# Routed-expert combine of the last batch in the second FFN layer: work split between VectorE and the ScalarE/GpSimd path, with scaling of batch 1 moved earlier

A Trainium2 kernel in raw Bass, reviewed for correctness before it was run.

## The reference

~~~python
import numpy as np
import jax
import jax.numpy as jnp
def _softmax(x, axis=-1):
    return jax.nn.softmax(x, axis=axis)
def _gelu(x):
    return jax.nn.gelu(x, approximate=True)
def _silu(x):
    return jax.nn.silu(x)
def _sigmoid(x):
    return jax.nn.sigmoid(x)
def _layernorm(x, axis=-1, eps=1e-05):
    m = jnp.mean(x, axis=axis, keepdims=True)
    v = jnp.var(x, axis=axis, keepdims=True)
    return (x - m) / jnp.sqrt(v + eps)
def _scatter_add(tgt, idx, src, axis=0):
    return tgt.at[idx].add(src)
def _segment_sum(src, seg, n):
    return jax.ops.segment_sum(src, seg, n)
kernel_name = 'mk_hybrid_d1_jaxref_r4_32e7fc'
def setup_inputs(seed: int=0):
    np.random.seed(seed)
    _w = jnp.asarray
    def _L0_attn_a_setup():
        import jax, jax.numpy as jnp
        import numpy as np
        B, S, D = (2, 512, 512)
        H, DH = (16, 128)
        key = jax.random.key(seed)
        k1, k2, k3 = jax.random.split(key, 3)
        x = jax.random.normal(k1, (B, S, D), dtype=jnp.float32)
        w_in = jax.random.normal(k2, (3 * H * DH, D), dtype=jnp.float32) * (1.0 / np.sqrt(D))
        w_out = jax.random.normal(k3, (D, H * DH), dtype=jnp.float32) * (1.0 / np.sqrt(H * DH))
        return {'x': x, 'w_in': w_in, 'w_out': w_out}
    _L0_attn_a_in = _L0_attn_a_setup()
    def _L0_attn_b_setup():
        import jax, jax.numpy as jnp
        import numpy as np
        B, S, D = (2, 512, 512)
        H = 16
        Q_LORA, KV_LORA = (384, 128)
        ROPE_DIM, NOPE_DIM, V_DIM = (64, 64, 128)
        Q_HEAD_DIM = NOPE_DIM + ROPE_DIM
        ROPE_THETA, ROPE_RATIO = (10000.0, 1.0)
        def _rope_tables(seq_len):
            half = ROPE_DIM // 2
            inv_freq = ROPE_RATIO / ROPE_THETA ** (jnp.arange(half, dtype=jnp.float32) * 2.0 / ROPE_DIM)
            freqs = jnp.arange(seq_len, dtype=jnp.float32)[:, None] * inv_freq[None, :]
            return (jnp.cos(freqs), jnp.sin(freqs))
        def _apply_rope(x, cos, sin):
            x_even = x[..., 0::2]
            x_odd = x[..., 1::2]
            r_even = x_even * cos - x_odd * sin
            r_odd = x_odd * cos + x_even * sin
            return jnp.stack([r_even, r_odd], axis=-1).reshape(x.shape)
        key = jax.random.key(seed)
        ks = jax.random.split(key, 6)
        std = 0.02
        return {'hidden_states': jax.random.normal(ks[0], (B, S, D), jnp.float32), 'Wqa': jax.random.normal(ks[1], (D, Q_LORA), jnp.float32) * std, 'Wqb': jax.random.normal(ks[2], (Q_LORA, H * Q_HEAD_DIM), jnp.float32) * std, 'Wkva': jax.random.normal(ks[3], (D, KV_LORA + ROPE_DIM), jnp.float32) * std, 'Wkvb': jax.random.normal(ks[4], (KV_LORA, H * (NOPE_DIM + V_DIM)), jnp.float32) * std, 'Wo': jax.random.normal(ks[5], (H * V_DIM, D), jnp.float32) * std}
    _L0_attn_b_in = _L0_attn_b_setup()
    def _L0_ffn_setup():
        import jax, jax.numpy as jnp
        import numpy as np
        K = 2
        def gelu(v):
            return jax.nn.gelu(v, approximate=False)
        key = jax.random.key(seed)
        ks = jax.random.split(key, 10)
        B, S, D, H, E = (4, 512, 512, 256, 8)
        SH = 2 * H
        u = lambda k_, shape, b: jax.random.uniform(k_, shape, jnp.float32, -b, b)
        return {'x': jax.random.normal(ks[0], (B, S, D), jnp.float32), 'gate_w': u(ks[1], (D, E), 1.0 / D), 'w1': u(ks[2], (E, D, H), 1.0 / D), 'b1': u(ks[3], (E, H), 1.0 / np.sqrt(D)), 'w2': u(ks[4], (E, H, D), 1.0 / H), 'b2': u(ks[5], (E, D), 1.0 / np.sqrt(H)), 'shared_w1': u(ks[6], (D, SH), 1.0 / D), 'shared_b1': u(ks[7], (SH,), 1.0 / np.sqrt(D)), 'shared_w2': u(ks[8], (SH, D), 1.0 / SH), 'shared_b2': u(ks[9], (D,), 1.0 / np.sqrt(SH))}
    _L0_ffn_in = _L0_ffn_setup()
    _d = {'L0_attn_a_x': _L0_attn_a_in['x'], 'L0_attn_a_w_in': _L0_attn_a_in['w_in'], 'L0_attn_a_w_out': _L0_attn_a_in['w_out'], 'L0_attn_b_Wqa': _L0_attn_b_in['Wqa'], 'L0_attn_b_Wqb': _L0_attn_b_in['Wqb'], 'L0_attn_b_Wkva': _L0_attn_b_in['Wkva'], 'L0_attn_b_Wkvb': _L0_attn_b_in['Wkvb'], 'L0_attn_b_Wo': _L0_attn_b_in['Wo'], 'L0_ffn_gate_w': _L0_ffn_in['gate_w'], 'L0_ffn_w1': _L0_ffn_in['w1'], 'L0_ffn_b1': _L0_ffn_in['b1'], 'L0_ffn_w2': _L0_ffn_in['w2'], 'L0_ffn_b2': _L0_ffn_in['b2'], 'L0_ffn_shared_w1': _L0_ffn_in['shared_w1'], 'L0_ffn_shared_b1': _L0_ffn_in['shared_b1'], 'L0_ffn_shared_w2': _L0_ffn_in['shared_w2'], 'L0_ffn_shared_b2': _L0_ffn_in['shared_b2']}
    _x0 = _d['L0_attn_a_x']
    _d['L0_attn_a_x'] = jax.random.normal(jax.random.fold_in(jax.random.key(seed), 1), (4, 512, 512), dtype=_x0.dtype)
    del _x0
    return _d
def reference(L0_attn_a_x, L0_attn_a_w_in, L0_attn_a_w_out, L0_attn_b_Wqa, L0_attn_b_Wqb, L0_attn_b_Wkva, L0_attn_b_Wkvb, L0_attn_b_Wo, L0_ffn_gate_w, L0_ffn_w1, L0_ffn_b1, L0_ffn_w2, L0_ffn_b2, L0_ffn_shared_w1, L0_ffn_shared_b1, L0_ffn_shared_w2, L0_ffn_shared_b2):
    def _L0_attn_a_ref(x, w_in, w_out):
        import jax, jax.numpy as jnp
        import numpy as np
        B, S, D = (2, 512, 512)
        H, DH = (16, 128)
        b, s, _ = x.shape
        projected = jnp.einsum('bsd,ed->bse', x, w_in)
        projected = projected.reshape(b, s, H, 3 * DH)
        q, k, v = jnp.split(projected, 3, axis=-1)
        scores = jnp.einsum('bqhd,bkhd->bhqk', q, k) * (1.0 / np.sqrt(DH))
        causal_mask = jnp.tril(jnp.ones((s, s), dtype=bool))
        scores = jnp.where(causal_mask, scores, jnp.float32(-jnp.inf))
        attn = jax.nn.softmax(scores, axis=-1)
        out = jnp.einsum('bhqk,bkhd->bqhd', attn, v)
        out = out.reshape(b, s, H * DH)
        return jnp.einsum('bse,de->bsd', out, w_out)
    def _L0_attn_b_ref(hidden_states, Wqa, Wqb, Wkva, Wkvb, Wo):
        import jax, jax.numpy as jnp
        import numpy as np
        B, S, D = (2, 512, 512)
        H = 16
        Q_LORA, KV_LORA = (384, 128)
        ROPE_DIM, NOPE_DIM, V_DIM = (64, 64, 128)
        Q_HEAD_DIM = NOPE_DIM + ROPE_DIM
        ROPE_THETA, ROPE_RATIO = (10000.0, 1.0)
        def _rope_tables(seq_len):
            half = ROPE_DIM // 2
            inv_freq = ROPE_RATIO / ROPE_THETA ** (jnp.arange(half, dtype=jnp.float32) * 2.0 / ROPE_DIM)
            freqs = jnp.arange(seq_len, dtype=jnp.float32)[:, None] * inv_freq[None, :]
            return (jnp.cos(freqs), jnp.sin(freqs))
        def _apply_rope(x, cos, sin):
            x_even = x[..., 0::2]
            x_odd = x[..., 1::2]
            r_even = x_even * cos - x_odd * sin
            r_odd = x_odd * cos + x_even * sin
            return jnp.stack([r_even, r_odd], axis=-1).reshape(x.shape)
        b, s, _ = hidden_states.shape
        scale = Q_HEAD_DIM ** (-0.5)
        q_latent = hidden_states @ Wqa
        q = (q_latent @ Wqb).reshape(b, s, H, Q_HEAD_DIM)
        q = jnp.transpose(q, (0, 2, 1, 3))
        q_nope, q_pe = (q[..., :NOPE_DIM], q[..., NOPE_DIM:])
        kv_comp = hidden_states @ Wkva
        c_kv, k_pe = (kv_comp[..., :KV_LORA], kv_comp[..., KV_LORA:])
        cos, sin = _rope_tables(s)
        q_pe = _apply_rope(q_pe, cos, sin)
        k_pe = _apply_rope(k_pe, cos, sin)
        kv = (c_kv @ Wkvb).reshape(b, s, H, NOPE_DIM + V_DIM)
        kv = jnp.transpose(kv, (0, 2, 1, 3))
        k_nope, v = (kv[..., :NOPE_DIM], kv[..., NOPE_DIM:])
        k_pe_b = jnp.broadcast_to(k_pe[:, None], (b, H, s, ROPE_DIM))
        q_full = jnp.concatenate([q_nope, q_pe], axis=-1)
        k_full = jnp.concatenate([k_nope, k_pe_b], axis=-1)
        scores = jnp.einsum('bhqd,bhkd->bhqk', q_full, k_full) * scale
        causal = jnp.tril(jnp.ones((s, s), dtype=bool))
        scores = jnp.where(causal[None, None], scores, jnp.finfo(scores.dtype).min)
        probs = jax.nn.softmax(scores, axis=-1)
        attn = jnp.einsum('bhqk,bhkd->bhqd', probs, v)
        out = jnp.transpose(attn, (0, 2, 1, 3)).reshape(b, s, H * V_DIM)
        return out @ Wo
    def _L0_ffn_ref(x, gate_w, w1, b1, w2, b2, shared_w1, shared_b1, shared_w2, shared_b2):
        import jax, jax.numpy as jnp
        import numpy as np
        K = 2
        def gelu(v):
            return jax.nn.gelu(v, approximate=False)
        B, S, D = x.shape
        E = gate_w.shape[1]
        xf = x.reshape(-1, D)
        logits = xf @ gate_w
        top_logits, top_idx = jax.lax.top_k(logits, K)
        top_gates = jax.nn.softmax(top_logits, axis=-1)
        gates = jnp.sum(jax.nn.one_hot(top_idx, E, dtype=xf.dtype) * top_gates[..., None], axis=1)
        h = gelu(jnp.einsum('nd,edh->neh', xf, w1) + b1)
        out_e = jnp.einsum('neh,ehd->ned', h, w2) + b2
        routed = jnp.einsum('ne,ned->nd', gates, out_e)
        shared = gelu(xf @ shared_w1 + shared_b1) @ shared_w2 + shared_b2
        return (routed + shared).reshape(B, S, D)
    x = L0_attn_a_x
    x = x + _L0_attn_a_ref(_layernorm(x, axis=-1), L0_attn_a_w_in, L0_attn_a_w_out)
    x = x + _L0_ffn_ref(_layernorm(x, axis=-1), L0_ffn_gate_w, L0_ffn_w1, L0_ffn_b1, L0_ffn_w2, L0_ffn_b2, L0_ffn_shared_w1, L0_ffn_shared_b1, L0_ffn_shared_w2, L0_ffn_shared_b2)
    x = x + _L0_attn_b_ref(_layernorm(x, axis=-1), L0_attn_b_Wqa, L0_attn_b_Wqb, L0_attn_b_Wkva, L0_attn_b_Wkvb, L0_attn_b_Wo)
    x = x + _L0_ffn_ref(_layernorm(x, axis=-1), L0_ffn_gate_w, L0_ffn_w1, L0_ffn_b1, L0_ffn_w2, L0_ffn_b2, L0_ffn_shared_w1, L0_ffn_shared_b1, L0_ffn_shared_w2, L0_ffn_shared_b2)
    return x
_drawn_inputs = setup_inputs
def setup_inputs(seed=0):
    import zlib
    import numpy as np
    out = dict(_drawn_inputs(seed))
    spreads = {}
    factors = {'L0_attn_b_Wqa': 8.0,
     'L0_attn_b_Wqb': 8.0,
     'L0_attn_b_Wkva': 3.727,
     'L0_attn_b_Wkvb': 3.785,
     'L0_attn_b_Wo': 3.716,
     'L0_ffn_w1': 8.0,
     'L0_ffn_b1': 8.0,
     'L0_ffn_w2': 8.0,
     'L0_ffn_shared_w1': 8.0,
     'L0_ffn_shared_b1': 8.0,
     'L0_ffn_shared_w2': 8.0}
    for name, (base, spread) in spreads.items():
        noise = np.random.default_rng([zlib.crc32(name.encode()), seed]).standard_normal(out[name].shape)
        drawn = base * np.exp(spread * noise) if base else spread * noise
        out[name] = jnp.asarray(drawn.astype(out[name].dtype))
    for name, factor in factors.items():
        out[name] = (out[name] * factor).astype(out[name].dtype)
    return out
~~~

## The kernel before

This version passed the check below.

Parts that the change does not touch are left out, as marked.

~~~python
from contextlib import ExitStack
import numpy as np
import concourse.bass as bass
from concourse import mybir
F32 = mybir.dt.float32
F32R = mybir.dt.float32r
BF16 = mybir.dt.bfloat16
I32 = mybir.dt.int32
U32 = mybir.dt.uint32
ALU = mybir.AluOpType
ACT = mybir.ActivationFunctionType
AX = mybir.AxisListType
P = 128
D = 512
KD = D // P
B = 4
S = 512
NT = S // P
H = 16
DH = 128
HALF = 64
QUARTER = 32
KQ = 3
E = 8
SHARED = 2
TOKENS = B * NT
CAP = B * S
TILES = B * S * 2 // P + E - 1
BLOCKS = E * (CAP // P) + 16
PIECES = 24
ROW = D + 16
STARTS = [0, 2 * NT, 3 * NT, TOKENS]
GROUPS = len(STARTS) - 1
GT = 2 * NT
WCOLS = 2 * (1024 + 1024)
SLOT = WCOLS + 264
HF = 256
KH = HF // P
SCALE = float(DH) ** -0.5
EPS = 1e-5
BIG = 1.0e30
FLT_MAX = 3.0e38
HI, LO = 0, 1
PT_MOV = [(0, 0, 512), (512, 128, 384), (1152, 256, 256), (896, 256, 256)]
PT_ZERO = 896
PT_COLS = 1408
S_AT = [0, 128, 384, 768]
S_COLS = 1280
# ... lines 49 to 64 left out
CONSTS = 7
# ... lines 66 to 79 left out
COUNT_SET = 9
# ... lines 81 to 144 left out
OPEN = -1
# ... lines 146 to 179 left out
def attend_tensor(nc, pe, m, a, mla, input_ready, first=nothing, after=nothing):
# ... lines 181 to 270 left out
    def combine(s, h):
# ... lines 272 to 274 left out
        product(nc, m.bank[3][:, :], m.w[HI][:, 576:576 + DH], m.w[LO][:, 576:576 + DH],
                m.w[HI][:, 1024:1536], m.w[LO][:, 1024:1536], True, True).then_inc(a.combined, 1)
    def step(h, odd, b, n1, n2, new=True, hook=nothing):
        s = 4 * h + b
# ... lines 279 to 324 left out
def split_weights(nc, act, m, a, mla, h, part, again, free=nothing):
# ... lines 326 to 335 left out
    if mla and part == 2:
        act.wait_ge(a.wo_loaded, 16 * h + 16)
        if again:
            act.wait_ge(a.combined, h)
        nc.scalar.activation(m.w[HI][:, dst[0]:dst[1]], m.wo_raw[:, 0:D], ACT.Copy).then_inc(a.w_hi, 1)
    else:
        nc.scalar.activation(m.w[HI][:, dst[0]:dst[1]], m.w_raw[:, src[0]:src[1]], ACT.Copy).then_inc(a.w_hi, 1)
def attend_scalar(nc, act, m, a, mla, free, first=nothing, mid=nothing, after=nothing, prepare=nothing):
# ... lines 344 to 370 left out
    def step(h, odd, b, n1, new=True, mid=None, hook=nothing):
# ... lines 372 to 398 left out
        if new:
            act.wait_ge(a.proj_done, proj * s + 2)
            if mla:
                nc.scalar.activation(m.xT[HI][0:HALF, b, KQ, :], m.bank[4][0:HALF, :], ACT.Copy).then_inc(a.k_hi, 1)
                if b == 0:
                    act.wait_ge(a.combined, h + 1)
                    if n1:
                        act.wait_ge(a.y_done, 16 * h - 8)
# ... lines 407 to 619 left out
PAIRS = H // 2
PAIR_PARTS = ((0, 512), (896, 1536), (512, 896), (896, 1536))
# ... lines 622 to 632 left out
def mla_tensor(nc, pe, m, a, input_ready, after=nothing):
# ... lines 634 to 687 left out
    def combine(s, p, odd):
# ... lines 689 to 691 left out
        product(nc, m.bank[3][:, :], m.w[HI][:, 896:1024], m.w[LO][:, 896:1024],
                m.w[HI][:, 1024:1536], m.w[LO][:, 1024:1536], True, True).then_inc(a.combined, 1)
    def step(p, b, odd, n1, n2, new=True):
        s = 8 * p + 2 * b + odd
# ... lines 696 to 726 left out
def split_pair(nc, act, m, a, p, part, free=nothing):
# ... lines 728 to 735 left out
    if part == 1 and not first_pair(p):
        act.wait_ge(a.combined, 2 * p)
    if part == 2:
        ge(act, a.proj_done, 8 * p)
    if part == 3:
        act.wait_ge(a.wo_loaded, 16 * p + 16)
        act.wait_ge(a.combined, 2 * p + 1)
    at = slice(*PAIR_PARTS[part])
    nc.scalar.activation(m.w[HI][:, at], pair_raw(m, part), ACT.Copy).then_inc(a.w_hi, 1)
# ... lines 745 to 749 left out
def mla_scalar(nc, act, m, a, free, mid=nothing, after=nothing):
# ... lines 751 to 760 left out
    def step(p, b, odd, n1, new=True, mid=None):
# ... lines 762 to 777 left out
        if new:
# ... lines 779 to 787 left out
            if b == 0:
                act.wait_ge(a.combined, 2 * p + odd + 1)
                if first_pair(p):
                    free(1)
# ... lines 792 to 957 left out
SMALL = 16 * 5
# ... lines 959 to 970 left out
LATENT_BANK = [0, 1, 2, 5, 6]
# ... lines 972 to 998 left out
def latent_scalar(nc, act, m, l, rt, first, scale, then):
    for b in range(B):
# ... lines 1001 to 1012 left out
        if b == 0:
            act.wait_ge(rt.combined, 4 * NT)
        nc.scalar.activation(m.ctok[:, b, :], m.bank[7][:, :], ACT.Copy).then_inc(l.tok_out, 1)
        act.wait_ge(l.rope_added, b + 1)
# ... lines 1017 to 1019 left out
def latent_vector(nc, dve, m, l, first, begin):
# ... lines 1021 to 1026 left out
    for b in range(B):
# ... lines 1028 to 1037 left out
        if b < B - 1:
            rotary(b)
def latent_gpsimd(nc, pool, m, l, a, sum_up, then, combined):
    for b in range(B):
        if b == 1:
            pool.wait_ge(l.rope_lo, b)
            sum_up(B - 1)
        if b == B - 1:
            pool.wait_ge(l.rope_lo, b)
            then()
            combined()
        pool.wait_ge(l.rope_out, b + 1)
        if b:
# ... lines 1051 to 1058 left out
READ = 2
RANKED = 6
PICKED = 14
PLACED = 20
CHAIN = 20
# ... lines 1064 to 1126 left out
RAMP = slice(0, E)
REGION = slice(E, 2 * E)
STEPS16 = slice(2 * E, 2 * E + 16)
COUNT = slice(2 * E + 16, 2 * E + 16 + TILES)
TOKEN = slice(COUNT.stop, COUNT.stop + TOKENS)
PAD = slice(TOKEN.stop, TOKEN.stop + 2)
PADS = slice(PAD.stop, PAD.stop + TILES)
TABLE = PADS.stop
E_AT, R_AT, END_AT = 0, TILES, 2 * TILES
# ... lines 1136 to 1161 left out
TABLES = 12
TABLES_OUT = 3
Y_BANK = [2, 5, 6, 7]
HQ_SLOT = [0, 1, 0, 1, 0, 0, 1, 0]
HQ_BEFORE = [None, None, 0, 1, 2, 4, 3, 5]
T_BANK = [3, 4]
H_BANK = [2, 7]
OUT_BANK = [5, 6]
RING = 6
Y_RING = 3
# ... lines 1172 to 1317 left out
    logits(2)
    down(0, (2, 3), placed=1)
    turn_logits(2)
    pe.wait_ge(f.gelu_done, KH * (s0 + 2))
    norm_tile(3, 0)
    norm_tile(3, 1)
    down(1, (0, 1))
    norm_tile(3, 2)
    norm_tile(3, 3)
    down(1, (2, 3))
    ready(3)
    logits(3)
    up(2, 2, 0)
    turn_logits(3)
    rank(1)
    up(2, 2, 1)
    up(3, 3, 0)
    pe.wait_ge(g.placed, GROUPS * L + 2)
    rank(2)
    up(3, 3, 1)
    down(2, (0, 1, 2, 3), placed=3)
    up(B, 0, 0)
    up(B, 0, 1)
    down(3, (0, 1, 2, 3))
    turn(0)
    turn(1)
    down(B, (0, 1))
    pe.wait_ge(rt.tables_out, TABLES_OUT * (L + 1))
    input_for(0)
    before, slot, coming = None, slot_for(expert_of(0)), None
    for i in range(TILES):
        route_up(i, slot)
        if i + 2 < TILES:
            turn(i + 2)
        if i:
            expert = route_down(i - 1, before, i + 1 < TILES)
        else:
            down(B, (2, 3))
            expert = expert_of(1)
            input_for(1)
        if i + 1 < TILES:
            coming = slot_for(expert)
        turn_hidden(i)
        before, slot = slot, coming
    up(B + 1, 1, 0)
    route_down(TILES - 1, before)
    up(B + 1, 1, 1)
    up(B + 2, 2, 0)
    up(B + 2, 2, 1)
    pe.wait_ge(rt.y_out, i0 + TILES)
    down(B + 1, (0, 1, 2, 3))
    up(B + 3, 3, 0)
    up(B + 3, 3, 1)
    down(B + 2, (0, 1, 2, 3))
    down(B + 3, (0, 1))
    tail(0, (0, 1))
    down(B + 3, (2,))
    tail(0, (2,))
    down(B + 3, (3,))
    tail(0, (3,))
def ffn_scalar(nc, act, m, n, f, g, rt, a, L, xs_d, root=nothing, tail=nothing):
    r, s0 = 2 * L + 1, 2 * B * L
    i0 = TILES * L
    def hidden(v, j):
        s, slot = s0 + v, HQ_SLOT[v]
        act.wait_ge(f.up_done, KH * s + j + 1)
        ge(act, f.h_lo, KH * s - KH + j + 1)
        if v == B + 1 and j == 0:
            act.wait_ge(rt.h_turned, i0 + TILES)
        nc.scalar.activation(m.hid[:, j, :], m.bank[j][:, :], ACT.Gelu,
                             bias=m.b1[:, v // B, j:j + 1]).then_inc(f.gelu_done, 1)
        act.wait_ge(f.gelu_done, KH * s + j + 1)
        if j == 0 and HQ_BEFORE[v] is not None:
            act.wait_ge(f.y_done, NT * (s0 + HQ_BEFORE[v] + 1))
        if j == 0 and v == B + 2:
            for i in range(TILES - Y_RING, TILES):
                act.wait_ge(rt.y_stored[i % Y_RING], ring_count(Y_RING, L, i))
        nc.scalar.activation(m.hq[HI][:, slot, j, :], m.hid[:, j, :], ACT.Copy).then_inc(f.h_hi, 1)
    def norm_tile(b, t):
        norm_tile_scalar(nc, act, m, n, r, b, t)
    def logits(b):
        act.wait_ge(g.lt_done, B * L + b + 1)
        ge(act, g.logits_done, B * L + b - 1)
        nc.scalar.activation(m.lt[b % 2], m.bank[3][0:2 * E, :], ACT.Copy).then_inc(g.lt_out, 1)
    def tag(q):
        act.wait_ge(g.chain, CHAIN * (GROUPS * L + q) + RANKED)
        n, at = group(q)
        first = STARTS[q] % GT
        nc.scalar.activation(m.rows[q > 0][:, first:first + n, D:ROW], m.meta[:, at, :], ACT.Copy).then_inc(g.tagged, 1)
    def input_hi(i):
        act.wait_ge(rt.turned, i0 + i + 1)
        ge(act, rt.up_done, i0 + i - 1)
        nc.scalar.activation(m.xsT[HI][i % 2], m.bank[T_BANK[i % 2]][:, :], ACT.Copy).then_inc(rt.xs_hi, 1)
    def load(i):
        act.wait_ge(rt.turned, i0 + i - RING + 1)
        act.wait_ge(rt.marked, 2 * (i0 + i - RING + 1))
        block = act.value_load(m.tab[0:1, R_AT + i:R_AT + i + 1], min_val=0, max_val=BLOCKS - 1)
        load_rows(act, m, rt, xs_d, i, block)
    def gelu(i):
        act.wait_ge(rt.biased, i0 + i + 1)
        nc.scalar.activation(m.hs[:, i % 2, :], m.hs[:, i % 2, :], ACT.Gelu).then_inc(rt.gelu_done, 1)
    def hidden_hi(i):
        act.wait_ge(rt.h_turned, i0 + i + 1)
        ge(act, rt.y_done, i0 + i - 1)
        nc.scalar.activation(m.hT[HI][:, i % 2, :], m.bank[H_BANK[i % 2]][:, 0:HF], ACT.Copy).then_inc(rt.h_hi, 1)
    logits(0)
    norm_root_scalar(nc, act, m, n, r, 2)
    hidden(0, 0)
    logits(1)
    hidden(0, 1)
    norm_root_scalar(nc, act, m, n, r, 3)
    norm_tile(2, 0)
    act.wait_ge(a.y_done, NT * B * H)
    hidden(1, 0)
    norm_tile(2, 1)
    norm_tile(2, 2)
    tag(0)
    hidden(1, 1)
    norm_tile(2, 3)
    logits(2)
    norm_tile(3, 0)
    norm_tile(3, 1)
    norm_tile(3, 2)
    norm_tile(3, 3)
    logits(3)
    tag(1)
    hidden(2, 0)
    hidden(2, 1)
    tag(2)
    hidden(3, 0)
    hidden(3, 1)
    hidden(B, 0)
    hidden(B, 1)
    act.wait_ge(f.h_lo, KH * (s0 + B + 1))
    act.wait_ge(f.y_done, NT * (s0 + B))
    act.wait_ge(rt.tables_out, TABLES_OUT * (L + 1))
    input_hi(0)
    input_hi(1)
    load(RING)
    for i in range(TILES):
        gelu(i)
        if i + 2 < TILES:
            input_hi(i + 2)
        if i + 1 + RING < TILES:
            load(i + 1 + RING)
        if i == 3:
            act.wait_ge(g.gated, 4 * L + 1)
            nc.scalar.activation(m.gap_exp[:, :], m.gap[:, :], ACT.Exp).then_inc(g.exp_done, 1)
        hidden_hi(i)
    for v in range(B + 1, 2 * B):
        hidden(v, 0)
        hidden(v, 1)
    root(0)
    tail(0)
    for b in range(1, B if L else 3):
        scale_scalar(nc, act, m, rt, g, L, b)
def ffn_vector(nc, dve, m, n, f, g, rt, a, L, stats=nothing, start=nothing, tail=nothing):
    r, s0 = 2 * L + 1, 2 * B * L
    i0 = TILES * L
    def rest(v, j):
        slot = HQ_SLOT[v]
        dve.wait_ge(f.h_hi, KH * (s0 + v) + j + 1)
        nc.vector.tensor_tensor(m.hq[LO][:, slot, j, :], m.hid[:, j, :], m.hq[HI][:, slot, j, :].bitcast(F32),
                                ALU.subtract).then_inc(f.h_lo, 1)
    def add(v, tiles=range(NT)):
        b = v % B
        if v < B and b < 2:
            dve.wait_ge(rt.restaged, GT * L + NT * (b + 1))
        for t in tiles:
            dve.wait_ge(f.y_done, NT * (s0 + v) + t + 1)
            xt = m.x[:, b * NT + t, :]
            nc.vector.tensor_tensor(xt, m.bank[Y_BANK[t]][:, :], xt, ALU.add).then_inc(f.y_added, 1)
    def norm_tile(b, t):
        norm_tile_vector(nc, dve, m, n, r, b, t)
    def input_lo(i):
        dve.wait_ge(rt.xs_hi, i0 + i + 1)
        nc.vector.tensor_tensor(m.xsT[LO][i % 2], m.bank[T_BANK[i % 2]][:, :], m.xsT[HI][i % 2].bitcast(F32),
                                ALU.subtract).then_inc(rt.xs_lo, 1)
    def mark(i):
        rows = m.xs[i % RING]
        nc.vector.tensor_scalar(m.first[:, i % 2:i % 2 + 1], rows[:, D + 1:D + 2], m.esc[:, i:i + 1], -float(B * S),
                                ALU.is_equal, ALU.mult).then_inc(rt.marked, 1)
        dve.wait_ge(rt.marked, 2 * (i0 + i) + 1)
        nc.vector.scalar_tensor_tensor(out=m.ids[:, i % IDS:i % IDS + 1], in0=m.first[:, i % 2:i % 2 + 1],
                                       scalar=rows[:, D:D + 1], in1=m.table[:, PADS.start + i:PADS.start + i + 1],
                                       op0=ALU.add, op1=ALU.min).then_inc(rt.marked, 1)
    def hidden_lo(i):
        dve.wait_ge(rt.h_hi, i0 + i + 1)
        nc.vector.tensor_tensor(m.hT[LO][:, i % 2, :], m.bank[H_BANK[i % 2]][:, 0:HF],
                                m.hT[HI][:, i % 2, :].bitcast(F32), ALU.subtract).then_inc(rt.h_lo, 1)
    def bias(i, expert):
        dve.wait_ge(rt.up_done, i0 + i + 1)
        ge(dve, rt.h_turned, i0 + i - 1)
        nc.vector.tensor_tensor(m.hs[:, i % 2, :], m.bank[i % 2][:, 0:HF],
                                m.b1s[:, bass.ds(expert % 2, 1), WCOLS:WCOLS + HF].rearrange("p a n -> p (a n)"),
                                ALU.add).then_inc(rt.biased, 1)
    def output(i, expert):
        dve.wait_ge(rt.y_done, i0 + i + 1)
        if i >= Y_RING:
            dve.wait_ge(rt.y_stored[i % Y_RING], ring_count(Y_RING, L, i - Y_RING))
        nc.vector.tensor_tensor(m.yb[i % Y_RING], m.bank[OUT_BANK[i % 2]][:, :],
                                m.b2[:, bass.ds(expert % 2, 1), :].rearrange("p a n -> p (a n)"),
                                ALU.add).then_inc(rt.y_out, 1)
    norm_stats_vector(nc, dve, m, n, r, 2)
    dve.wait_ge(a.av_done, B * H)
    if not L:
        dve.wait_ge(m.prep_stored, 32 * PIECES)
        dve.wait_ge(m.filled, 32 * PIECES)
        dve.wait_ge(m.bias_stored, 16)
    norm_start_vector(nc, dve, m, n, r, 2)
    rest(0, 0)
    rest(0, 1)
    norm_stats_vector(nc, dve, m, n, r, 3)
    norm_tile(2, 0)
    norm_tile(2, 1)
    pick_vector(nc, dve, m, g, L, 0)
    rest(1, 0)
    norm_tile(2, 2)
    rest(1, 1)
    norm_tile(2, 3)
    place_vector(nc, dve, m, g, L, 0)
    norm_start_vector(nc, dve, m, n, r, 3)
    add(0)
    norm_tile(3, 0)
    norm_tile(3, 1)
    add(1, (0, 1))
    norm_tile(3, 2)
    norm_tile(3, 3)
    pick_vector(nc, dve, m, g, L, 1)
    add(1, (2, 3))
    place_vector(nc, dve, m, g, L, 1)
    rest(2, 0)
    pick_vector(nc, dve, m, g, L, 2)
    rest(2, 1)
    place_vector(nc, dve, m, g, L, 2)
    tables_vector(nc, dve, m, rt, L)
    rest(3, 0)
    rest(3, 1)
    add(2)
    rest(B, 0)
    rest(B, 1)
    add(3)
    dve.wait_ge(rt.tables_out, TABLES_OUT * (L + 1))
    input_lo(0)
    mark(0)
    input_lo(1)
    mark(1)
    add(B, (0, 1))
    before = None
    for i in range(TILES):
        expert = dve.value_load(m.tab[0:1, E_AT + i:E_AT + i + 1], min_val=0, max_val=E - 1)
        bias(i, expert)
        if i + 2 < TILES:
            input_lo(i + 2)
            mark(i + 2)
        if i:
            output(i - 1, before)
        else:
            add(B, (2, 3))
        if i == 3:
            gate_vector(nc, dve, m, g, L)
        hidden_lo(i)
        before = expert
    output(TILES - 1, before)
    rest(B + 1, 0)
    rest(B + 1, 1)
    rest(B + 2, 0)
    rest(B + 2, 1)
    add(B + 1)
    combine_vector(nc, dve, m, rt, L, 0)
    rest(B + 3, 0)
    rest(B + 3, 1)
    stats(0)
    start(0)
    add(B + 2)
    tail(0, (0, 1))
    if not L:
        add(B + 3, (0, 1))
        tail(0, (2,))
        add(B + 3, (2,))
        tail(0, (3,))
        add(B + 3, (3,))
    if L:
        gather_vector(nc, dve, m, f, rt, L, 1)
        gather_vector(nc, dve, m, f, rt, L, 2)
        add(B + 3)
        gather_vector(nc, dve, m, f, rt, L, 3)
def combine_vector(nc, dve, m, rt, L, b):
    dve.wait_ge(rt.ys_in[b], YS_LOADS[b] * (L + 1))
    for t in range(NT):
        i = NT * b + t
        c = TOKENS * L + i
        xt = m.x[:, i, :]
        for k in range(2):
            if k:
                dve.wait_ge(rt.combined, 2 * c + 1)
            nc.vector.scalar_tensor_tensor(out=xt, in0=m.ys[L][b][k][t], scalar=m.g12[:, k, i:i + 1],
                                           in1=xt, op0=ALU.mult, op1=ALU.add).then_inc(rt.combined, 1)
    dve.wait_ge(rt.combined, 2 * (TOKENS * L + NT * (b + 1)))
def scale_scalar(nc, act, m, rt, g, L, b):
    act.wait_ge(g.gated, 4 * (L + 1))
    act.wait_ge(rt.ys_in[b], YS_LOADS[b] * (L + 1))
    for t in range(NT):
        i = NT * b + t
        for k in range(2):
            y = m.ys[L][b][k][t]
            nc.scalar.activation(y, y, ACT.Copy, scale=m.g12[:, k, i:i + 1]).then_inc(rt.scaled, 1)
def sum_gpsimd(nc, pool, m, rt, L, b):
    for t in range(NT):
        c = (TOKENS - NT) * L + NT * (b - 1) + t
        pool.wait_ge(rt.scaled, 2 * c + 2)
        first, second = (m.ys[L][b][k][t] for k in range(2))
        nc.gpsimd.tensor_tensor(first, first, second, ALU.add).then_inc(rt.summed, 1)
    pool.wait_ge(rt.summed, (TOKENS - NT) * L + NT * b)
def gather_vector(nc, dve, m, f, rt, L, b):
    dve.wait_ge(f.y_added, NT * (2 * B * L + B + b + 1))
    for t in range(NT):
        dve.wait_ge(rt.summed, (TOKENS - NT) * L + NT * (b - 1) + t + 1)
        xt = m.x[:, NT * b + t, :]
        nc.vector.tensor_tensor(xt, m.ys[L][b][0][t], xt, ALU.add).then_inc(rt.combined, 2)
    dve.wait_ge(rt.combined, 2 * (TOKENS * L + NT * (b + 1)))
YS_LOADS = [32, 32, 128, 32]
IDS = 8
def ffn_gpsimd(nc, pool, m, n, f, g, rt, a, L, xs_d, ys_d):
    r = 2 * L + 1
    i0 = TILES * L
    def restage(i):
        b, t = i // NT, i % NT
        if t == 0:
            pool.wait_ge(n.newton, 5 * (B * r + b + 1))
        nc.gpsimd.tensor_scalar(m.rows[0][:, i, 0:D], m.x[:, i, :], m.moments[:, b, t, 0:1], m.rstd[:, b, t:t + 1],
                                ALU.subtract, ALU.mult).then_inc(rt.restaged, 1)
    def scatter(i):
        if i in STARTS:
            q = STARTS.index(i)
            pool.wait_ge(g.placed, GROUPS * L + q + 1)
            pool.wait_ge(g.tagged, GROUPS * L + q + 1)
            if i == 0:
                pool.wait_ge(rt.restaged, GT * (L + 1))
        half = i // GT
        for k in range(2):
            nc.gpsimd.indirect_dma_start(xs_d, bass.IndirectOffsetOnAxis(ap=m.pos[:, k, i:i + 1], axis=0),
                                         m.rows[half][:, i % GT, :], None).then_inc(rt.scattered[half], 16)
    def scatter_out(i):
        pool.wait_ge(rt.marked, 2 * (i0 + i + 1))
        pool.wait_ge(rt.y_out, i0 + i + 1)
        nc.gpsimd.indirect_dma_start(ys_d, bass.IndirectOffsetOnAxis(ap=m.ids[:, i % IDS:i % IDS + 1], axis=0),
                                     m.yb[i % Y_RING], None).then_inc(rt.y_stored[i % Y_RING], 16)
    pool.wait_ge(a.av_done, B * H)
    for i in range(GT):
        restage(i)
    pool.wait_ge(m.filled, 32 * PIECES)
    for i in range(TOKENS):
        scatter(i)
    for i in range(TILES):
        scatter_out(i)
    for b in range(1, B if L else 3):
        sum_gpsimd(nc, pool, m, rt, L, b)
def load_rows(eng, m, rt, xs_d, i, block):
    rows = xs_d.rearrange("(r p) d -> r p d", p=P)[bass.ds(block, 1), :, :].rearrange("r p d -> p (r d)")
    eng.dma_start(m.xs[i % RING], rows).then_inc(rt.xs_loaded[i % RING], 16)
def load_split(sp, ws, piece, at, dst, sem):
    for part in (HI, LO):
        src = ws[piece, :, 1024 * part + at.start:1024 * part + at.stop]
        sp.dma_start(dst[part].bitcast(F32), src).then_inc(sem, 16)
def ffn_sync(nc, sp, m, n, f, g, rt, a, L, ws, b1r, bs, xs_d, ys_d, between=nothing, after=nothing):
    r, s0, i0 = 2 * L + 1, 2 * B * L, TILES * L
    whole = slice(0, 1024)
    def load_up(e):
        s = e % 2
        sp.dma_start(m.slots[:, s, 0:2048].bitcast(F32), ws[2 * e, :, :]).then_inc(rt.w_ready, 16)
    def load_down(e):
        s = e % 2
        sp.dma_start(m.slots[:, s, 2048:WCOLS].bitcast(F32), ws[2 * e + 1, :, :]).then_inc(rt.w_ready, 16)
    def load_bias(e):
        sp.dma_start(m.b1s[:, e % 2, WCOLS:WCOLS + HF], b1r[e:e + 1, :].to_broadcast([P, HF])).then_inc(rt.w_ready, 16)
        sp.dma_start(m.b2[:, e % 2, :], bs[e:e + 1, :].to_broadcast([P, D])).then_inc(rt.w_ready, 16)
    def load_slot(e):
        load_up(e)
        load_down(e)
        load_bias(e)
    def load_output(b):
        rows = ys_d[0:2 * B * S, :].rearrange("(k b p t) d -> k b p t d", k=2, b=B, t=NT)
        for k in range(2):
            for dst, tiles in m.ys_parts[L][b][k]:
                sp.dma_start(dst, rows[k, b, :, tiles, :]).then_inc(rt.ys_in[b], 16)
    sp.wait_ge(m.prep_stored, 32 * PIECES)
    sp.wait_ge(a.w_lo, 2 * H)
    sp.wait_ge(a.wo_lo, H)
    load_split(sp, ws, 2 * E + 3, whole, [t[:, :] for t in m.wob_flat], f.w2b_in)
    sp.wait_ge(a.proj_done, a.projections * B * H)
    load_split(sp, ws, 2 * E, whole, [t[:, 0:1024] for t in m.w], f.w1_in)
    sp.wait_ge(a.y_done, NT * B * H)
    load_split(sp, ws, 2 * E + 1, whole, m.wo1, f.w2_in)
    sp.wait_ge(a.av_done, B * H)
    load_split(sp, ws, 2 * E + 2, whole, (m.pt_hi[:, 0:1024], m.pt_lo[:, 0:1024]), f.w1b_in)
    sp.wait_ge(m.bias_stored, 16)
    if L:
        sp.wait_ge(rt.w_ready, 64 * E)
    sp.wait_ge(rt.scattered[0], 32 * GT * (L + 1))
    load_slot(0)
    sp.wait_ge(rt.tables_out, TABLES_OUT * (L + 1))
    sp.wait_ge(rt.scattered[1], 32 * GT * (L + 1))
    for i in range(RING):
        if i == 2:
            sp.wait_ge(f.up_done, KH * (s0 + B + 1))
        block = sp.value_load(m.tab[0:1, R_AT + i:R_AT + i + 1], min_val=0, max_val=BLOCKS - 1)
        load_rows(sp, m, rt, xs_d, i, block)
    sp.wait_ge(rt.w_ready, 64 * (E * L + 1))
    load_slot(1)
    load_split(sp, ws, 2 * E + 2, whole, [t[:, 0:1024] for t in m.w], f.w1_in)
    sp.wait_ge(f.y_done, NT * (s0 + B))
    between()
    for e in range(2, E):
        end = sp.value_load(m.tab[0:1, END_AT + e - 2:END_AT + e - 1], min_val=1, max_val=TILES)
        sp.wait_ge(rt.w_ready, 64 * (E * L + e))
        sp.wait_ge(rt.up_done, end + i0)
        load_up(e)
        sp.wait_ge(rt.y_done, end + i0)
        load_down(e)
        sp.wait_ge(rt.y_out, end + i0)
        load_bias(e)
    for i in range(TILES - Y_RING, TILES):
        sp.wait_ge(rt.y_stored[i % Y_RING], ring_count(Y_RING, L, i))
    for b in range(B if L else B - 1):
        load_output(b)
    if L == 0:
        sp.wait_ge(f.up_done, KH * (s0 + 2 * B))
        after()
        sp.wait_ge(f.y_done, NT * (s0 + 2 * B))
        load_output(B - 1)
class NormSems:
    def __init__(self, sem):
        self.stats_done = sem("stats_done")
        self.moments_done = sem("moments_done")
        self.var_done = sem("var_done")
        self.root_done = sem("root_done")
        self.newton = sem("newton")
        self.normed = sem("normed")
        self.turned = sem("turned")
        self.xt_hi = sem("xt_hi")
        self.xt_lo = sem("xt_lo")
class AttendSems:
    def __init__(self, sem, mla):
        self.w_loaded = sem("w_loaded")
        self.wo_loaded = sem("wo_loaded")
        self.w_hi = sem("w_hi")
        self.w_lo = sem("w_lo")
        self.wo_hi = sem("wo_hi")
        self.wo_lo = sem("wo_lo")
        self.proj_done = sem("proj_done")
        self.q_hi = sem("q_hi")
        self.q_lo = sem("q_lo")
        self.k_hi = sem("k_hi")
        self.k_lo = sem("k_lo")
        self.v_hi = sem("v_hi")
        self.v_lo = sem("v_lo")
        self.scores_done = sem("scores_done")
        self.masked = sem("masked")
        self.probs_ready = sem("probs_ready")
        self.inverted = sem("inverted")
        self.pt_done = sem("pt_done")
        self.pt_hi = sem("pt_hi")
        self.pt_lo = sem("pt_lo")
        self.av_done = sem("av_done")
        self.o_hi = sem("o_hi")
        self.o_lo = sem("o_lo")
        self.y_done = sem("y_done")
        self.y_added = sem("y_added")
        self.projections = 1 if mla else 2
        self.parts = 2
        if mla:
            self.keys_done = sem("keys_done")
            self.combined = sem("combined")
            self.nope_out = sem("nope_out")
            self.rope_out = sem("rope_out")
            self.rope_added = sem("rope_added")
        else:
            self.v_done = sem("v_done")
            self.vw_loaded = sem("vw_loaded")
            self.vw_hi = sem("vw_hi")
            self.vw_lo = sem("vw_lo")
class LatentSems:
    def __init__(self, sem):
        self.w_in = sem("w_in")
        self.done = sem("done")
        self.hi = sem("hi")
        self.lo = sem("lo")
        self.ckv_out = sem("ckv_out")
        self.tok_done = sem("tok_done")
        self.tok_out = sem("tok_out")
        self.rope_out = sem("rope_out")
        self.rope_added = sem("rope_added")
        self.rope_hi = sem("rope_hi")
        self.rope_lo = sem("rope_lo")
class GateSems:
    def __init__(self, sem):
        self.lt_done = sem("lt_done")
        self.lt_out = sem("lt_out")
        self.logits_done = sem("logits_done")
        self.chain = sem("chain")
        self.rank_done = sem("rank_done")
        self.placed = sem("placed")
        self.tagged = sem("tagged")
        self.gated = sem("gated")
        self.exp_done = sem("exp_done")
class RouteSems:
    def __init__(self, sem):
# ... lines 1826 to 1844 left out
        self.scaled = sem("scaled")
        self.summed = sem("summed")
        self.ys_in = [sem(f"ys_in{b}") for b in range(B)]
        self.combined = sem("combined")
class ExpertSems:
    def __init__(self, sem):
# ... lines 1851 to 1862 left out
def program(nc, x_in, wa, wva, woa, wb, wob, rope, gate, b1, wr, b1r, b2r, b2s, table, out):
    with ExitStack() as ctx:
        def sb(name, shape, dt=F32):
            return ctx.enter_context(nc.sbuf_tensor(name, shape, dt))
# ... lines 1867 to 1877 left out
        def named(prefix):
            return lambda name: ctx.enter_context(nc.semaphore(f"{prefix}_{name}"))
# ... lines 1880 to 1927 left out
        m.rows = [full(f"rows{i}", "arena", slice(i * SLOT, i * SLOT + GT * ROW))[:, :].rearrange("p (t n) -> p t n", t=GT)
                  for i in range(2)]
        m.meta = sb("meta", [P, TOKENS, ROW - D])
        m.xs = singles + [t[:, k * ROW:(k + 1) * ROW] for t in doubles for k in range(2)]
        m.yb = [full("yb0", "hq_hi", slice(1536, 2048))[:, :], full("yb1", "hq_lo", slice(1536, 2048))[:, :], m.w_raw[:, 1024:1536]]
# ... lines 1933 to 1958 left out
        m.base, m.totals, m.need, m.scan = sb("base", [P, GROUPS, E]), sb("totals", [P, E]), sb("need", [P, 20]), sb("scan", [P, 2, 12])
        m.posf, m.pos, m.g12 = sb("posf", [P, 2, GT]), sb("pos", [P, 2, TOKENS], U32), sb("g12", [P, 2, TOKENS])
        m.tab = sb("tab", [P, 2 * TILES + E], I32)
        m.top1, m.top2, m.gap, m.gap_exp = (sb(n, [P, TOKENS]) for n in ("top1", "top2", "gap", "gap_exp"))
        m.rank = sb("rank", [P, GT])
        m.esc, m.first, m.ids = sb("esc", [P, TILES]), sb("first", [P, 2]), sb("ids", [P, IDS], U32)
# ... lines 1965 to 1969 left out
        m.bank = [ctx.enter_context(nc.psum_tensor(f"bank{i}", [P, 512], F32)) for i in range(8)]
        m.const_set = ctx.enter_context(nc.semaphore("const_set"))
        x_loaded = [ctx.enter_context(nc.semaphore(f"x_loaded{b}")) for b in range(B)]
        x0_loaded = [ctx.enter_context(nc.semaphore(f"x0_loaded{t}")) for t in range(NT)]
        small_loaded, m.gw_split, m.b2_summed, stored, m.bias_stored, m.rope_loaded, m.rezeroed = (
            ctx.enter_context(nc.semaphore(n)) for n in ("small_loaded", "gw_split", "b2_summed", "stored", "bias_stored", "rope_loaded", "rezeroed"))
        m.zeros_set, m.count_set, m.raw_loaded, m.prep_hi, m.prep_lo, m.prep_stored, m.filled = (
            ctx.enter_context(nc.semaphore(n)) for n in ("zeros_set", "count_set", "raw_loaded", "prep_hi", "prep_lo", "prep_stored", "filled"))
        ws, bs, ys_d = (nc.dram_tensor(n, shape, F32, kind="Internal").ap() for n, shape in (
            ("split_w", (PIECES, P, 2048)), ("sum_b2", (E, D)), ("routed_y", (2 * B * S + TILES * P, D))))
        xs_d = [nc.dram_tensor(f"sorted_x{i}", (BLOCKS * P, ROW), F32, kind="Internal").ap() for i in range(2)]
# ... lines 1981 to 1987 left out
        def _(sp):
# ... lines 1989 to 2014 left out
            ffn_sync(nc, sp, m, n, f, g, rt, a1, 0, ws, b1r, bs, xs_d[0], ys_d, load_wkva, load_wqa)
            sp.wait_ge(rt.combined, 4 * NT)
            sp.dma_start(m.rope[HALF:P, 0, :], rope[0, :, :]).then_inc(m.rope_loaded, 16)
            sp.dma_start(m.rope[HALF:P, 1, :], rope[1, :, :]).then_inc(m.rope_loaded, 16)
# ... lines 2019 to 2021 left out
            for b in range(B - 1):
                sp.wait_ge(rt.combined, 2 * (TOKENS + NT * (b + 1)))
                sp.dma_start(out[b, :, :].rearrange("(t p) d -> p t d", p=P),
                             m.x[:, b * NT:(b + 1) * NT, :]).then_inc(stored, 16)
            for t in range(NT):
                sp.wait_ge(rt.combined, 2 * (TOKENS + NT * (B - 1) + t + 1))
                sp.dma_start(out[B - 1, t * P:(t + 1) * P, :], m.x[:, (B - 1) * NT + t, :]).then_inc(stored, 16)
            sp.wait_ge(stored, 16 * (B - 1 + NT))
        @block.gpsimd
        def _(pool):
# ... lines 2032 to 2038 left out
            def last_combined():
                pool.wait_ge(rt.combined, 2 * TOKENS)
                nc.gpsimd.memset(m.pt_hi[:, PT_ZERO:PT_ZERO + P].bitcast(F32), 0.0).then_inc(m.rezeroed, 1)
                nc.gpsimd.memset(m.pt_lo[:, PT_ZERO:PT_ZERO + P].bitcast(F32), 0.0).then_inc(m.rezeroed, 1)
                pool.wait_ge(m.rezeroed, 2)
            latent_gpsimd(nc, pool, m, lat, a2, lambda b: sum_gpsimd(nc, pool, m, rt, 0, b), lambda: [rest_pair(nc, pool, m, a2, 0, part) for part in range(3)],
                          last_combined)
            mla_gpsimd(nc, pool, m, a2)
# ... lines 2047 to 2081 left out
        def _(act):
# ... lines 2083 to 2093 left out
            latent_scalar(nc, act, m, lat, rt, woven(nothing, root(2), nothing, tile(2)),
                          lambda: scale_scalar(nc, act, m, rt, g, 0, B - 1),
                          lambda: [split_pair(nc, act, m, a2, 0, part) for part in range(3)])
            mla_scalar(nc, act, m, a2, lambda i: act.wait_ge(lat.done, (KQ + 2) * B), root(3), tiles(3))
            ffn_scalar(nc, act, m, n, f, g, rt, a2, 1, xs_d[1])
        @block.vector
        def _(dve):
# ... lines 2101 to 2125 left out
            ffn_vector(nc, dve, m, n, f, g, rt, a1, 0, stats(2), start(2), tiles(2))
            latent_vector(nc, dve, m, lat, woven(lambda b: gather_vector(nc, dve, m, f, rt, 0, b), stats(2), start(2), tile(2)), start(2))
            dve.wait_ge(lat.rope_added, B)
            mla_vector(nc, dve, m, a2, lambda b: stats(3)(1) if b else both(3)(0), lambda: start(3)(1), tiles(3))
# ... lines 2130 to 2165 left out
def kernel(**inputs):
# ... lines 2167 to 2199 left out
    table = np.concatenate([E - np.arange(E), CAP * np.arange(E), [-1], P * np.arange(1, 16), np.arange(TILES)])
    table = np.concatenate([np.broadcast_to(table, (P, table.size)), B * S + S * (np.arange(TOKENS)[None] // NT) + NT * lane + np.arange(TOKENS)[None] % NT,
                            np.full((P, 1), 1 << 20), np.full((P, 1), -1),
                            2 * B * S + P * np.arange(TILES)[None] + lane], axis=1).astype(np.float32)
# ... lines 2204 to 2213 left out
    args = [nc.dram_tensor("dram_" + k, v.shape, mybir.dt.from_np(v.dtype), kind="ExternalInput").ap() for k, v in arrays.items()]
    args.append(nc.dram_tensor("dram_out", (B, S, D), F32, kind="ExternalOutput").ap())
# ... lines 2216 to 2219 left out
~~~

## The change

The change shortens the tail of the second FFN layer. Batch 3's four token tiles are divided: VectorE folds tiles 0 and 1 straight into `m.x` with the fused multiply-add of `combine_vector`, while tiles 2 and 3 (`LATE`) still go through ScalarE scaling, GpSimd summing and a VectorE gather. ScalarE also scales batch 1 before the last shared-expert hidden block, so that GpSimd can start summing sooner. A helper, `scaled_before`, keeps the semaphore counts consistent for partial tile ranges.

~~~diff
--- before.py
+++ after.py
@@ -1464,14 +1464,20 @@
             act.wait_ge(g.gated, 4 * L + 1)
             nc.scalar.activation(m.gap_exp[:, :], m.gap[:, :], ACT.Exp).then_inc(g.exp_done, 1)
         hidden_hi(i)
     for v in range(B + 1, 2 * B):
+        if L and v == 2 * B - 1:
+            scale_scalar(nc, act, m, rt, g, L, 1)
         hidden(v, 0)
         hidden(v, 1)
     root(0)
     tail(0)
-    for b in range(1, B if L else 3):
-        scale_scalar(nc, act, m, rt, g, L, b)
+    if L:
+        scale_scalar(nc, act, m, rt, g, L, 2)
+        scale_scalar(nc, act, m, rt, g, L, B - 1, LATE)
+    else:
+        scale_scalar(nc, act, m, rt, g, L, 1)
+        scale_scalar(nc, act, m, rt, g, L, 2)
 def ffn_vector(nc, dve, m, n, f, g, rt, a, L, stats=nothing, start=nothing, tail=nothing):
     r, s0 = 2 * L + 1, 2 * B * L
     i0 = TILES * L
     def rest(v, j):
@@ -1600,40 +1606,44 @@
     if L:
         gather_vector(nc, dve, m, f, rt, L, 1)
         gather_vector(nc, dve, m, f, rt, L, 2)
         add(B + 3)
-        gather_vector(nc, dve, m, f, rt, L, 3)
-def combine_vector(nc, dve, m, rt, L, b):
+        combine_vector(nc, dve, m, rt, L, B - 1, range(LATE.start))
+        gather_vector(nc, dve, m, f, rt, L, B - 1, LATE)
+LATE = range(2, NT)
+def combine_vector(nc, dve, m, rt, L, b, tiles=range(NT)):
     dve.wait_ge(rt.ys_in[b], YS_LOADS[b] * (L + 1))
-    for t in range(NT):
+    for t in tiles:
         i = NT * b + t
         c = TOKENS * L + i
         xt = m.x[:, i, :]
         for k in range(2):
             if k:
                 dve.wait_ge(rt.combined, 2 * c + 1)
             nc.vector.scalar_tensor_tensor(out=xt, in0=m.ys[L][b][k][t], scalar=m.g12[:, k, i:i + 1],
                                            in1=xt, op0=ALU.mult, op1=ALU.add).then_inc(rt.combined, 1)
-    dve.wait_ge(rt.combined, 2 * (TOKENS * L + NT * (b + 1)))
-def scale_scalar(nc, act, m, rt, g, L, b):
+    dve.wait_ge(rt.combined, 2 * (TOKENS * L + NT * b + tiles.stop))
+def scaled_before(L, b, t, tiles):
+    return (TOKENS - NT) * L + NT * (b - 1) + t - tiles.start
+def scale_scalar(nc, act, m, rt, g, L, b, tiles=range(NT)):
     act.wait_ge(g.gated, 4 * (L + 1))
     act.wait_ge(rt.ys_in[b], YS_LOADS[b] * (L + 1))
-    for t in range(NT):
+    for t in tiles:
         i = NT * b + t
         for k in range(2):
             y = m.ys[L][b][k][t]
             nc.scalar.activation(y, y, ACT.Copy, scale=m.g12[:, k, i:i + 1]).then_inc(rt.scaled, 1)
-def sum_gpsimd(nc, pool, m, rt, L, b):
-    for t in range(NT):
-        c = (TOKENS - NT) * L + NT * (b - 1) + t
+def sum_gpsimd(nc, pool, m, rt, L, b, tiles=range(NT)):
+    for t in tiles:
+        c = scaled_before(L, b, t, tiles)
         pool.wait_ge(rt.scaled, 2 * c + 2)
         first, second = (m.ys[L][b][k][t] for k in range(2))
         nc.gpsimd.tensor_tensor(first, first, second, ALU.add).then_inc(rt.summed, 1)
-    pool.wait_ge(rt.summed, (TOKENS - NT) * L + NT * b)
-def gather_vector(nc, dve, m, f, rt, L, b):
+    pool.wait_ge(rt.summed, scaled_before(L, b, tiles.stop, tiles))
+def gather_vector(nc, dve, m, f, rt, L, b, tiles=range(NT)):
     dve.wait_ge(f.y_added, NT * (2 * B * L + B + b + 1))
-    for t in range(NT):
-        dve.wait_ge(rt.summed, (TOKENS - NT) * L + NT * (b - 1) + t + 1)
+    for t in tiles:
+        dve.wait_ge(rt.summed, scaled_before(L, b, t, tiles) + 1)
         xt = m.x[:, NT * b + t, :]
         nc.vector.tensor_tensor(xt, m.ys[L][b][0][t], xt, ALU.add).then_inc(rt.combined, 2)
     dve.wait_ge(rt.combined, 2 * (TOKENS * L + NT * (b + 1)))
 YS_LOADS = [32, 32, 128, 32]
@@ -1670,10 +1680,12 @@
     for i in range(TOKENS):
         scatter(i)
     for i in range(TILES):
         scatter_out(i)
-    for b in range(1, B if L else 3):
-        sum_gpsimd(nc, pool, m, rt, L, b)
+    sum_gpsimd(nc, pool, m, rt, L, 1)
+    sum_gpsimd(nc, pool, m, rt, L, 2)
+    if L:
+        sum_gpsimd(nc, pool, m, rt, L, B - 1, LATE)
 def load_rows(eng, m, rt, xs_d, i, block):
     rows = xs_d.rearrange("(r p) d -> r p d", p=P)[bass.ds(block, 1), :, :].rearrange("r p d -> p (r d)")
     eng.dma_start(m.xs[i % RING], rows).then_inc(rt.xs_loaded[i % RING], 16)
 def load_split(sp, ws, piece, at, dst, sem):
~~~

## The check

The check is the build for the chip, then a run in the instruction-level simulator with its race detector on. The run must end, and the outputs must be finite and agree with the reference within bounds. The ways it can end:

A. it passes
B. a data race: two accesses to the same memory (SBUF, PSUM or DRAM) that nothing orders, a PSUM bank conflict among them
C. a semaphore race: a wait that different increments can meet, or an increment or clear that is not ordered with a wait and can change what the wait sees
D. deadlock or hang: instructions wait on each other for ever, whether the build finds the cycle, the simulator stops, or the run times out
E. NaN or inf turns up in an output or on the way
F. wrong values: finite, but they differ from the reference by more than the check allows
G. a read of memory that was never written or still holds another tile's data, or an access out of bounds
H. the build refuses the kernel: no space, an operand or instruction that the hardware rules do not allow, or a check of the builder such as low-precision accumulation
I. the chip stops the program with an error

## The review, before the run

**Counts of `rt.scaled` and `rt.summed`.** Layer 0 still scales batches 1, 2 and 3 in full, so it ends at scaled = 24 and summed = 12. In layer 1, batch 1 adds 8, batch 2 adds 8 and `LATE` adds 4.
- `scaled_before(1,1,0)` is 12. GpSimd waits for 26, which is 24 plus the first pair.
- For batch 3, t = 2, the helper gives 12+8+2-2 = 20. The wait is 42 = 24+16+2.
- The closing GpSimd wait is 22 = 12+8+2. The gather waits are 21 and 22. All are reachable and exact.

**Counts of `rt.combined`.**
- Layer 0 ends at 32. Layer 1 goes to 40 (`combine_vector` 0), 48 and 56 (gathers 1 and 2).
- The new combine takes 57 to 60. Its inner waits `2 * c + 1` are 57 and 59, and its closing wait is 2*(16+12+2) = 60.
- The `LATE` gather reaches 62 and 64.
- SyncE's per-tile store waits of 58, 60, 62 and 64 line up with finished tiles. All increments come from VectorE in order, as before.

**Deadlock.** The early `scale_scalar(..., L, 1)` waits for `g.gated` and `rt.ys_in[1]`. In layer 1 SyncE issues all four `load_output` calls right after the `y_stored` waits. Those depend on the routed loop, not on `hidden(2 * B - 1, ...)`. VectorE's gather 2 needs scale 2, which follows hidden block 7. That block's `rest` comes earlier on VectorE than the gathers. No cycle found.

**`m.ys` buffers.** Tiles 0 and 1 of batch 3 are now touched only by the load DMA and by VectorE, which waits `rt.ys_in[b]` for 64. Tiles 2 and 3 keep the old chain. No tile is scaled twice or left unscaled.

**`m.g12`.** ScalarE waits for `g.gated`, and VectorE later waits on `rt.summed`, so the gates are ordered before the new combine.

**`LATE`.** It is defined below `ffn_scalar` but read only when the functions run. Safe.

**Numerics.** The sum is (x + g1·y1) + g2·y2 instead of x + (g1·y1 + g2·y2), both in fp32. This is negligible.

**`m.x` of batch 3, the doubtful place.** The sequence on VectorE is now `add(B + 3)` followed directly by `combine_vector(nc, dve, m, rt, L, B - 1, range(LATE.start))`.
- `add` writes `m.x[:, 12..15, :]` and increments `f.y_added`. The combine's first instruction reads and rewrites `m.x[:, 12, :]`.
- The replaced call, `gather_vector`, opens with `dve.wait_ge(f.y_added, NT * (2 * B * L + B + b + 1))`, here 64. That orders VectorE's read after VectorE's own write.
- `combine_vector` has no such wait. It waits only for `rt.ys_in[b]`, a DMA count unrelated to the adds.
- The `LATE` gather does wait for 64, but after the combine has run.

Program order on VectorE does not replace that wait. The Trainium skill's VectorE page says the drain does not make a same-engine read-after-write safe without a semaphore. The same page reports that one intervening op removed the stale read on hardware, so three adds may hide it there. That is not an ordering edge for a race detector. The code itself waits on `rt.combined` between its two multiply-adds on one tile.

**Indirect ordering.** For batch 0 the old use of `combine_vector` was covered. Banks 2, 5, 6 and 7 are reused after `add(B)`, so TensorE must have seen those adds before later results that VectorE waits for. For `add(B + 3)` nothing follows: it is the last use of the Y banks, and its later `y_done` waits concern other tiles' products. So tile 12 has neither a direct nor an indirect edge. Tile 13 is probably covered by the wait for 57 if in-order completion is credited.

Least trust: the missing `f.y_added` wait ahead of the new combine. The remaining doubt is whether the detector credits in-order VectorE execution across three intervening instructions.

Chances: A 0.24, B 0.68, C 0.02, D 0.02, E 0.005, F 0.02, G 0.005, H 0.005, I 0.005.

Forecast: B

## The result

The version failed with a data race.

~~~text
RaceCondition: Single-core race (core 0)
READ(x) without proper synchronization with prior op WRITE(x) which is DVE instruction #3845, but this READ is only synchronized with DVE instructions through #3844.
Prior Instruction I-11919 : DVE TensorTensor wait:S[expert_y_done]>=61 out=[dt.float32@x_set+6144:[[8192, 128], [1, 512]]] in=[dt.float32@bank2_set:[[512, 128], [1, 512]], dt.float32@x_set+6144:[[8192, 128], [1, 512]]] op=AluOpType.add  update:S[expert_y_added]++1
Current Instruction I-11927 : DVE TensorScalarPtr wait:S[route_ys_in3]>=64 out=[dt.float32@x_set+6144:[[8192, 128], [1, 512]]] in=[dt.float32@arrived_xT_hi_71_set:[[2048, 128], [1, 512]], dt.float32@g12_set+12:[[32, 128], [1, 1]], dt.float32@x_set+6144:[[8192, 128], [1, 512]]] op0=AluOpType.mult reverse0=False op1=AluOpType.add reverse1=False apply_transpose=False is_tensor_scalar_addr=False is_scalar_tensor_tensor=True is_tensor_tensor_scan=False negate_second_output=False  update:S[route_combined]++1
~~~

## The repair

A later version passed the same check. Against the failing version:

~~~diff
--- before.py
+++ after.py
@@ -1601,18 +1601,19 @@
         add(B + 3, (0, 1))
         tail(0, (2,))
         add(B + 3, (2,))
         tail(0, (3,))
         add(B + 3, (3,))
     if L:
         gather_vector(nc, dve, m, f, rt, L, 1)
         gather_vector(nc, dve, m, f, rt, L, 2)
         add(B + 3)
+        dve.wait_ge(f.y_added, NT * (2 * B * (L + 1)))
         combine_vector(nc, dve, m, rt, L, B - 1, range(LATE.start))
         gather_vector(nc, dve, m, f, rt, L, B - 1, LATE)
 LATE = range(2, NT)
 def combine_vector(nc, dve, m, rt, L, b, tiles=range(NT)):
     dve.wait_ge(rt.ys_in[b], YS_LOADS[b] * (L + 1))
     for t in tiles:
         i = NT * b + t
         c = TOKENS * L + i
         xt = m.x[:, i, :]
~~~

## Why

**The two accesses.** In `ffn_vector` with `L` = 1, `add(B + 3)` is now followed directly by `combine_vector(nc, dve, m, rt, L, B - 1, range(LATE.start))`. Both run on VectorE and both work on batch 3 of `m.x`.

The tool's operands identify the trips.
- The earlier instruction waits for `expert_y_done` at 61. The wait in `add` is `NT * (s0 + v) + t + 1`. With s0 = 8, v = 7 and t = 0 that gives 4·15 + 1 = 61, so this is the first of the four adds. It writes x tile 12, at offset 12·512 = 6144, from bank 2, which is `Y_BANK[0]`.
- The later instruction waits for `route_ys_in3` at 64, which is `YS_LOADS[3] * (L + 1)` = 32·2. Its scalar is `g12_set+12`, so k = 0 and i = 12. It is the first multiply-add of the new combine and reads x tile 12 at the same offset.

**Why nothing orders them.** In the old code the call after `add(B + 3)` was `gather_vector` for batch 3. That function opens with `dve.wait_ge(f.y_added, NT * (2 * B * L + B + b + 1))`, here 4·16 = 64, so the adds had finished before x was read.

`combine_vector` has no such wait. Its only opening wait is on `rt.ys_in[b]`, which DMA loads raise. SyncE issues those loads after the routed outputs have been stored, so the wait says nothing about the later adds.

The tool says that the read is synchronized only through DVE instruction #3844, while the write is #3845. This fits the last wait before `add(B + 3)` that concerns VectorE's own results. It closes the gather of batch 2 with `rt.combined` at 2·(16 + 12) = 56. The message does not name #3844, so that match is an inference.

The `LATE` gather still waits for 64, but it stands after the combine and cannot protect it.

**Tile 13.** Its first multiply-add comes after the combine's inner wait for `2 * c + 1` = 57 on tile 12. VectorE's increment for tile 12 comes after all four adds in its queue. If in-order completion is credited, tile 13 is therefore covered. The run stopped at tile 12 and does not show this.

**The repair.** It adds one line between the two calls: `dve.wait_ge(f.y_added, NT * (2 * B * (L + 1)))`. With L = 1 this is 4·16 = 64. Each layer runs `add` over eight values of v with four tiles each, so 32 increments per layer and 64 in all. The wait is reachable, and it passes only when the last add has completed, so it covers tiles 12 and 13 together.

This is a real ordering edge and not merely a way to quiet the check: the semaphore is incremented by the adds that write x. It is also the value that the replaced gather used to wait for. The wait for 64 inside the `LATE` gather becomes redundant for this batch but stays harmless.

**What has nothing to do with it.** The earlier `scale_scalar` for batch 1, `scaled_before`, the new GpSimd calls and the place where `LATE` is defined are left as they were by the repair. The repaired version passed, so their counts stand under this check.

**Not settled.** The lines of `down`, `turn_hidden` and `route_down` and of the semaphore setup are left out, so it is not visible in print whether waits in TensorE code order the other use of `combine_vector`, for batch 0, against `add(B)`. The passing run shows only that the detector accepts it.

## On a chip

Harm on a chip is possible but not shown, and no chip run is given. The Trainium skill's VectorE page says that the drain does not make a same-engine read-after-write safe, but also that one intervening VectorE op removed the stale reads it measured. Here three adds stand between the write and the read of tile 12, so the result would probably be right by timing, without an ordering edge that guarantees it.

## The review in hindsight

The review forecast B and named the instruction pair the tool reported: the write of `m.x[:, 12, :]` in `add(B + 3)` and the first read in the new combine. The deciding step was to set the opening waits of the replaced and the replacing call side by side: "`combine_vector` has no such wait. It waits only for `rt.ys_in[b]`, a DMA count unrelated to the adds." It then looked for an indirect edge and found none for tile 12, which the message confirms.

It also closed the nearest escape, that the `LATE` gather waits for 64, by noting that this wait comes after the combine. Its open question was whether the detector credits in-order VectorE execution across three adds. The run answers that it does not, without a semaphore wait.

One statement went further than the print allows: for batch 0, "TensorE must have seen those adds" rests on waits in TensorE code (`down`, `turn_hidden`, `route_down`) that is left out. The passing versions agree with the outcome but do not show that this is the reason. The forecast did not depend on it.

## What to carry to other kernels

When one helper call is replaced by another on the same data, list the waits at the head of the old helper and check that each is still met before the new helper's first access. A wait can protect a read-after-write on a single engine: the race detector did not accept VectorE program order, even with three instructions between. A helper that is safe at one call site may rely on waits made elsewhere, so recheck its ordering at every new call site.
